# A change to a kernel

A Trainium2 kernel in raw Bass. Each change is traced through the code before it is run; then its result is given, and at the end why.

## The inputs

From the reference program:

~~~python
kernel_name = 'mk_xattn_ffn_d2_seqx_r4_91e8bc'
~~~

The reference program's inputs, by name, type and shape:

~~~text
x: float32 [4, 512, 512]
ctx_1024: float32 [4, 512, 256]
L0_xattn_in_proj_w: float32 [512, 256]
L0_xattn_conv_w: float32 [512, 1, 4]
L0_xattn_conv_b: float32 [512]
L0_xattn_x_proj_w: float32 [48, 512]
L0_xattn_dt_proj_w: float32 [512, 16]
L0_xattn_dt_proj_b: float32 [512]
L0_xattn_A_log: float32 [512, 16]
L0_xattn_D: float32 [512]
L0_ffn_Wr: float32 [512, 32]
L0_ffn_Wg: float32 [32, 512, 352]
L0_ffn_Wu: float32 [32, 512, 352]
L0_ffn_Wd: float32 [32, 352, 512]
L0_ffn_Wsg: float32 [512, 1408]
L0_ffn_Wsu: float32 [512, 1408]
L0_ffn_Wsd: float32 [1408, 512]
L0_ffn_Wse: float32 [512, 1]
L1_xattn_Wq: float32 [512, 512]
L1_xattn_bq: float32 [512]
L1_xattn_Wk: float32 [256, 512]
L1_xattn_bk: float32 [512]
L1_xattn_Wv: float32 [256, 512]
L1_xattn_bv: float32 [512]
L1_xattn_Wkv_dca: float32 [256, 1024]
L1_xattn_bkv_dca: float32 [1024]
L1_xattn_qn_w: float32 [32]
L1_xattn_qn_b: float32 [32]
L1_xattn_kn_w: float32 [32]
L1_xattn_kn_b: float32 [32]
L1_xattn_kn_dca_w: float32 [32]
L1_xattn_kn_dca_b: float32 [32]
L1_xattn_Wo: float32 [512, 512]
L1_xattn_bo: float32 [512]
L1_ffn_router_w: float32 [512, 32]
L1_ffn_router_bias: float32 [32]
L1_ffn_w_gate: float32 [32, 512, 256]
L1_ffn_w_up: float32 [32, 512, 256]
L1_ffn_w_down: float32 [32, 256, 512]
L1_ffn_sw_gate: float32 [512, 512]
L1_ffn_sw_up: float32 [512, 512]
L1_ffn_sw_down: float32 [512, 512]
~~~

## The kernel

This version passes the check below. Parts that the changes do not touch are left out, as marked.

~~~python
from contextlib import ExitStack
import numpy as np
import concourse.bass as bass
from concourse import mybir
F32 = mybir.dt.float32
BF16 = mybir.dt.bfloat16
I32 = mybir.dt.int32
ALU = mybir.AluOpType
ACT = mybir.ActivationFunctionType
AX_X = mybir.AxisListType.X
P = 128
B, S, H = 4, 512, 512
T = B * S
NT = T // P
TB = S // P
# ... lines 16 to 54 left out
    def sb(self, name, shape, dt=F32):
        return self.ctx.enter_context(self.nc.sbuf_tensor(name, shape, dt))
# ... lines 57 to 93 left out
            pool.iota(idx_i[:, :], [[CAP, E]], base=1, channel_multiplier=0).then_inc(filled, 1)
            pool.iota(tile_i[:, :], [[1, 2]], base=0, channel_multiplier=2).then_inc(filled, 1)
            pool.wait_ge(filled, 7)
            pool.affine_select(out=c["ident"][:, :], in_=c["ident"][:, :], compare_op=ALU.not_equal, fill=1.0,
                               base=0, pattern=[[-1, P]], channel_multiplier=1).then_inc(made, 1)
            pool.affine_select(out=tri_all[:, :], in_=tri_all[:, :], compare_op=ALU.is_gt, fill=0.0,
                               base=0, pattern=[[1, P]], channel_multiplier=-1).then_inc(made, 1)
        @block.vector
        def _(dve):
            dve.wait_ge(made, 2)
            dve.wait_ge(filled, 7)
            dve.tensor_copy(c["before_bf"][:, :], tri_all[:, :]).then_inc(cast, 1)
            dve.tensor_copy(c["slot0"][:, :], idx_i[:, :]).then_inc(cast, 1)
            dve.tensor_copy(c["tile_no"][:, :], tile_i[:, :]).then_inc(cast, 1)
def mamba_stage(nc, pl0, c, I, D, x):
    with ExitStack() as ctx:
        pl = Pools(nc, ctx)
        ctx.callback(pl.clear)
        RING = 4
        HB = TB // 2
        N_IT = B * NST
        w_in = pl.sb("w_in", [P, KC, H])
        w_xp = pl.sb("w_xp", [P, KH, XD])
        w_dt = pl.sb("w_dt", [RK, H])
        conv_w = pl.sb("conv_w", [P, TB, CONV])
        conv_b = pl.sb("conv_b", [P, TB])
        dt_b = pl.sb("dt_b", [P, TB])
        a_log = pl.sb("a_log", [P, NST, TB])
        a_neg = pl.sb("a_neg", [P, NST, TB])
        d_col = pl.sb("d_col", [P, TB])
        d_diag = pl.sb("d_diag", [P, TB, P])
        one = pl.sb("one", [P, 1])
# ... lines 126 to 131 stand in the diff
        dt = pl.sb("dt", [P, 2, TB, S])
        du = pl.sb("du", [P, 2, TB, S])
        e1 = pl.sb("e1", [P, TB, S])
        w1 = pl.sb("w1", [P, TB, S])
        gate = pl.sb("gate", [P, TB, S])
        dA = pl.sb("dA", [P, 2, TB, S])
        hs = pl.sb("hs", [P, 2, TB, S])
        hc = pl.sb("hc", [P, 2, TB, S])
        bcst = pl.sb("bcst", [P, RING, 2, S])
        st = pl.sb("st", [P, NT, 6])
        mv = pl.sb("mv", [P, NT, 2])
        ve = pl.sb("ve", [P, NT])
        rs = pl.sb("rs", [P, NT])
        nb = pl.sb("nb", [P, NT])
        ps_y = pl.ps("ps_y", [P, TB, S])
        ps_b = pl.ps("ps_b", [P, HB, S])
        ps_w = pl.ps("ps_w", [P, 2, S])
        sem = {n: pl.sem0("m_" + n) for n in (
# ... lines 150 to 156 stand in the diff
        half = lambda h: slice(h * HB, (h + 1) * HB)
        FILLS = (T + P) // P + 1 + n_zero
        def convolved(b, t):
            return t + 1 if b == 0 else TB * b - HB + t + 1
        with nc.Block() as block:
            @block.sync
            def _(sp):
                def context(b):
                    sp.dma_start(ctxT[:, :, :], I["ctxT"][:, b * S:(b + 1) * S].rearrange("(k p) n -> p k n", p=P))\
                      .then_inc(sem["ctxin"], 16)
                def spread(it):
                    b, n, q = it // NST, it % NST, it % RING
                    if it >= RING:
                        sp.wait_ge(sem["dBu"], 2 * (it - RING + 1))
                        sp.wait_ge(sem["hc"], 2 * (it - RING + 1))
                    for w in range(2):
                        r = b * 2 * NST + w * NST + n
                        sp.dma_start(bcst[:, q, w, :], D["bc"][r:r + 1, :].to_broadcast([P, S])).then_inc(bcin[q], 16)
                def rows_out(b):
                    sp.wait_ge(sem["xdc"], b + 1)
                    sp.dma_start(D["bc"][b * 2 * NST:(b + 1) * 2 * NST, :], xd[RK:XD, :]).then_inc(sem["bcout"], 16)
                    sp.wait_ge(sem["bcout"], 16 * (b + 1))
                sp.dma_start(w_in[:, :, :], I["in_projT"].rearrange("(k p) n -> p k n", p=P)).then_inc(sem["win"], 16)
                context(0)
                for dst, src in ((conv_w[:, :, :], I["conv_w"].rearrange("(t p) j -> p t j", p=P)),
                                 (conv_b[:, :], I["conv_b"]), (dt_b[:, :], I["dt_b"]),
                                 (d_col[:, :], I["d_col"]),
                                 (w_xp[:, :, :], I["x_projT"].rearrange("(k p) n -> p k n", p=P)),
                                 (w_dt[:, :], I["dt_projT"]),
                                 (a_log[:, :, :], I["a_log"].rearrange("p (n t) -> p n t", t=TB))):
                    sp.dma_start(dst, src).then_inc(sem["weights"], 16)
                sp.dma_start(x[:, :, :], I["x"].rearrange("(t p) h -> p t h", p=P)).then_inc(sem["xin"], 16)
# ... lines 189 to 201 left out
            def _(pool):
                def fill(i):
                    wide = bc(c["zeros"][:, :], 1, H // P)
                    if i <= (T + P) // P:
                        r = T + i * P
                        pool.dma_start(D["x0"][r:r + P, :].rearrange("p (c z) -> p c z", z=P), wide).then_inc(sem["zfill"], 16)
                    else:
                        r = (i - (T + P) // P - 1) * P
                        pool.dma_start(D["xs0"][r:r + P, 0:H].rearrange("p (c z) -> p c z", z=P), wide).then_inc(sem["zfill"], 16)
                        pool.dma_start(D["xs0"][r:r + P, H:], c["zeros"][:, 0:XW - H]).then_inc(sem["zfill"], 16)
                pool.wait_ge(sem["ve"], 1)
                pool.tensor_tensor(rs[:, :], ve[:, :], c["minus_half"][:, 0:NT], ALU.pow).then_inc(sem["rs"], 1)
                for it in range(N_IT):
# ... lines 215 to 218 left out
                    for h in range(2):
# ... lines 220 to 224 left out
                        pool.tensor_tensor(hc[:, it % 2, half(h), :], hs[:, it % 2, half(h), :],
                                           bc(bcst[:, q, 1, :], 1, HB), ALU.mult).then_inc(sem["hc"], 1)
                pool.wait_ge(sem["zfill"], 16 * (FILLS + n_zero))
            @block.scalar
            def _(act):
                def padded(b, ts):
                    for t in ts:
                        act.wait_ge(sem["inproj"], TB * b + t + 1)
                        if b == 1:
                            act.wait_ge(sem["tapped"], HB)
                        if b > 0:
                            act.wait_ge(sem["conv"], convolved(b - 1, t if b > 1 else HB - 1))
                        act.activation(xpad[:, t, CONV - 1:], ps_w[:, t % 2, :], ACT.Copy).then_inc(sem["xpadc"], 1)
                def inner(b, ts):
                    for t in ts:
                        if b == 0 and t >= HB:
                            act.wait_ge(sem["tapped"], t - HB + 1)
                            src = e1[:, t, :]
                        else:
                            act.wait_ge(sem["conv"], convolved(b, t))
                            src = ps_w[:, t % 2, :]
# ... lines 246 to 248 left out
                        act.activation(u[:, t, :], src, ACT.Silu, bias=conv_b[:, t:t + 1])\
                           .then_inc(sem["u"], 1)
                def gates(b):
                    act.wait_ge(sem["nb"], 1)
                    act.wait_ge(sem["rs"], 1)
                    if b > 0:
                        act.wait_ge(sem["tr"], TB * b)
                    for t in range(TB):
                        j = b * TB + t
                        act.activation(gate[:, t, :], x[:, j, :], ACT.Silu, scale=rs[:, j:j + 1],
                                       bias=nb[:, j:j + 1]).then_inc(sem["gate"], 1)
                def rows(b):
# ... lines 261 to 263 left out
                    act.activation(xd[:, :], ps_w[0:XD, 0, :], ACT.Copy).then_inc(sem["xdc"], 1)
                def steps(b, ts):
                    for t in ts:
                        act.wait_ge(sem["dtmm"], TB * b + t + 1)
                        if b > 0:
                            act.wait_ge(sem["soft"], TB)
                        if b > 1:
                            act.wait_ge(sem["dtsum"], TB * (b - 1))
                        act.activation(e1[:, t, :], ps_w[:, t % 2, :], ACT.Abs, bias=dt_b[:, t:t + 1])\
                           .then_inc(sem["abs"], 1)
                        act.activation(dt[:, b % 2, t, :], ps_w[:, t % 2, :], ACT.Relu, bias=dt_b[:, t:t + 1])\
                           .then_inc(sem["relu"], 1)
                def powers(b):
                    for t in range(TB):
                        act.wait_ge(sem["abs"], TB * b + t + 1)
                        act.activation(e1[:, t, :], e1[:, t, :], ACT.Exp, scale=-1.0).then_inc(sem["exp"], 1)
                def past_one(b):
                    for t in range(TB):
                        act.wait_ge(sem["exp"], TB * b + t + 1)
                        act.activation(w1[:, t, :], e1[:, t, :], ACT.Identity, bias=one[:, 0:1]).then_inc(sem["onep"], 1)
                def summed(b, ts):
                    for t in ts:
                        act.wait_ge(sem["dtsum"], TB * (b - 1) + t + 1)
                        act.activation(dt[:, b % 2, t, :], ps_w[:, t % 2, :], ACT.Copy).then_inc(sem["dt"], 1)
                def added(b, ts):
                    for t in ts:
                        act.wait_ge(sem["tr"], TB * b + t + 1)
                        act.activation(x[:, b * TB + t, :], ps_w[:, t % 2, :], ACT.Copy).then_inc(sem["xadd"], 1)
                def logs(b):
                    for t in range(TB):
                        act.wait_ge(sem["corr"], TB * b + t + 1)
                        act.activation(w1[:, t, :], w1[:, t, :], ACT.Ln).then_inc(sem["ln"], 1)
                act.wait_ge(sem["weights"], 16 * 7)
                act.activation(a_neg[:, :, :], a_log[:, :, :], ACT.Exp).then_inc(sem["aexp"], 1)
# ... lines 298 to 306 stand in the diff
                for it in range(N_IT):
                    b, n = it // NST, it % NST
                    if b > 0:
                        if n == 3:
                            added(b - 1, (0, 1))
                        if n == 4:
                            added(b - 1, (2, 3))
                    if b < B - 1:
                        if n == 6:
                            padded(b + 1, (0, 1))
                        if n == 7:
                            padded(b + 1, (2, 3))
                        if n == 8:
                            inner(b + 1, (0, 1))
                        if n == 9:
                            inner(b + 1, (2, 3))
                    if n == 10:
                        gates(b)
                    if b < B - 1:
                        if n == 10:
                            rows(b + 1)
                        if n == 11:
                            steps(b + 1, (0, 1))
                        if n == 12:
                            steps(b + 1, (2, 3))
                            powers(b + 1)
                            past_one(b + 1)
                        if n == 14:
                            logs(b + 1)
                        if n == 15:
                            summed(b + 1, range(TB))
                    for h in range(2):
                        if n == 0:
                            act.wait_ge(sem["dt"], TB * b + (h + 1) * HB)
                        if it >= 2:
                            act.wait_ge(sem["scan"], 2 * (it - 2) + h + 1)
                        for t in range(h * HB, (h + 1) * HB):
                            i = act.activation(dA[:, it % 2, t, 1:], dt[:, b % 2, t, 1:], ACT.Exp, scale=a_neg[:, n, t:t + 1])
                        i.then_inc(sem["dA"], 1)
            @block.vector
            def _(dve):
                dve.memset(xpad[:, :, 0:CONV - 1], 0.0).then_inc(sem["pad"], 1)
                dve.memset(dA[:, :, :, 0:1], 0.0).then_inc(sem["diag"], 1)
                dve.memset(one[:, :], 1.0).then_inc(sem["pad"], 1)
                dve.wait_ge(sem["weights"], 16 * 7)
                for t in range(TB):
                    for j in range(CONV):
                        dve.tensor_scalar(c_diag[:, t, j, :], c["ident"][:, :], conv_w[:, t, j:j + 1], None, ALU.mult)\
                           .then_inc(sem["diag"], 1)
                for t in range(TB):
                    dve.tensor_scalar(d_diag[:, t, :], c["ident"][:, :], d_col[:, t:t + 1], None, ALU.mult)\
                       .then_inc(sem["diag"], 1)
                dve.tensor_scalar(minus[:, :], c["ident"][:, :], -1.0, None, ALU.mult).then_inc(sem["diag"], 1)
                dve.wait_ge(sem["aexp"], 1)
                dve.tensor_scalar(a_neg[:, :, :], a_neg[:, :, :], -1.0, None, ALU.mult).then_inc(sem["aneg"], 1)
                def taps():
                    for t in range(HB, TB):
                        dve.wait_ge(sem["xpadc"], t + 1)
                        dve.tensor_scalar(e1[:, t, :], xpad[:, t, 0:S], conv_w[:, t, 0:1], None, ALU.mult).then_inc(sem["tap"], 1)
                        for j in range(1, CONV):
                            dve.wait_ge(sem["tap"], (t - HB) * (CONV - 1) + j)
# ... lines 368 to 377 stand in the diff
                    dve.wait_ge(sem["stats"], 2 * NT)
                    dve.tensor_scalar(ve[:, :], mv[:, :, 1], LN_EPS, None, ALU.add).then_inc(sem["ve"], 1)
                def offsets():
                    dve.wait_ge(sem["rs"], 1)
                    dve.scalar_tensor_tensor(out=nb[:, :], in0=mv[:, :, 0], scalar=-1.0, in1=rs[:, :],
                                             op0=ALU.mult, op1=ALU.mult).then_inc(sem["nb"], 1)
                def corrections(b, ts=range(TB)):
                    for t in ts if b == 0 else ():
                        dve.wait_ge(sem["exp"], TB * b + t + 1)
                        dve.tensor_scalar(w1[:, t, :], e1[:, t, :], 1.0, None, ALU.add).then_inc(sem["onep"], 1)
                    for t in ts:
                        dve.wait_ge(sem["onep"], TB * b + t + 1)
                        dve.scalar_tensor_tensor(out=e1[:, t, :], in0=w1[:, t, :], scalar=-1.0, in1=e1[:, t, :],
                                                 op0=ALU.add, op1=ALU.subtract).then_inc(sem["corr"], 1)
                def softened(ts):
                    for t in ts:
                        dve.wait_ge(sem["ln"], t + 1)
                        dve.tensor_tensor(e1[:, t, :], w1[:, t, :], e1[:, t, :], ALU.subtract).then_inc(sem["soft"], 1)
                def steps(b, ts=range(TB)):
                    for t in ts if b == 0 else ():
                        dve.wait_ge(sem["soft"], TB * b + t + 1)
                        dve.wait_ge(sem["relu"], TB * b + t + 1)
                        dve.tensor_tensor(dt[:, b % 2, t, :], dt[:, b % 2, t, :], e1[:, t, :], ALU.add)\
                           .then_inc(sem["dt"], 1)
                    for t in ts:
                        dve.wait_ge(sem["dt"], TB * b + t + 1)
                        dve.wait_ge(sem["u"], TB * b + t + 1)
                        dve.tensor_tensor(du[:, b % 2, t, :], dt[:, b % 2, t, :], u[:, t, :], ALU.mult)\
                           .then_inc(sem["du"], 1)
                def gated(b):
                    for t in range(TB):
                        dve.wait_ge(sem["gate"], TB * b + t + 1)
                        dve.wait_ge(sem["sum"], 2 * (NST * (b + 1) - 1) + t // HB + 1)
                        dve.tensor_tensor(gate[:, t, :], ps_y[:, t, :], gate[:, t, :], ALU.mult).then_inc(sem["yz"], 1)
                def added(b, ts):
                    for t in ts:
                        dve.wait_ge(sem["tr"], TB * b + t + 1)
                        xt = x[:, b * TB + t, :]
                        dve.tensor_tensor(xt, ps_w[:, t % 2, :], xt, ALU.add).then_inc(sem["xadd"], 1)
                def core(it, halves=range(2)):
                    b, n, q = it // NST, it % NST, it % RING
                    dve.wait_ge(bcin[q], 32 * (it // RING + 1))
                    for h in halves:
                        if it > 0 or h > 0:
                            dve.wait_ge(sem["scan"], 2 * it + h)
                        dve.tensor_tensor(ps_b[:, :, :], du[:, b % 2, half(h), :], bc(bcst[:, q, 0, :], 1, HB), ALU.mult)\
                           .then_inc(sem["dBu"], 1)
                        dve.wait_ge(sem["dBu"], 2 * it + h + 1)
                        dve.wait_ge(sem["dA"], 2 * it + h + 1)
                        if it >= 2:
                            dve.wait_ge(sem["hc"], 2 * (it - 2) + h + 1)
                        dve.tensor_tensor_scan(hs[:, it % 2, half(h), :].rearrange(flat),
                                               dA[:, it % 2, half(h), :].rearrange(flat),
# ... lines 431 to 447 stand in the diff
                        if n == 1:
                            gated(b - 1)
                    if b < B - 1:
                        if n == 13:
                            corrections(b + 1)
                        if n == 15:
                            steps(b + 1)
                    core(it)
                gated(B - 1)
                added(B - 1, range(TB))
            @block.tensor
            def _(pe):
                def project(b, ts):
                    pe.wait_ge(sem["ctxin"], 16 * (b + 1))
                    for t in ts:
                        if b == 0:
                            if t >= 2:
                                pe.wait_ge(sem["xpadc"], t - 1)
                        else:
                            pe.wait_ge(sem["xadd"], TB * (b - 1))
                            if t >= 2:
                                pe.wait_ge(sem["xpadc"], TB * b + t - 1)
                            else:
                                pe.wait_ge(sem["dt"], TB * b)
                        for k in range(KC):
                            i = pe.matmul(ps_w[:, t % 2, :], w_in[:, k, t * P:(t + 1) * P], ctxT[:, k, :],
                                          start=k == 0, stop=k == KC - 1)
                        i.then_inc(sem["inproj"], 1)
                def convolve(b, ts):
                    for t in ts:
                        pe.wait_ge(sem["xpadc"], TB * b + min(t + 3, TB))
                        if t >= 2:
                            pe.wait_ge(sem["u"], TB * b + t - 1)
                        for j in range(CONV):
                            i = pe.matmul(ps_w[:, t % 2, :], c_diag[:, t, j, :], xpad[:, t, j:j + S],
                                          start=j == 0, stop=j == CONV - 1)
                        i.then_inc(sem["conv"], 1)
                def rows(b):
                    pe.wait_ge(sem["u"], TB * (b + 1))
                    for k in range(KH):
                        i = pe.matmul(ps_w[0:XD, 0, :], w_xp[:, k, :], u[:, k, :], start=k == 0, stop=k == KH - 1)
                    i.then_inc(sem["xproj"], 1)
                def steps(b, ts):
                    pe.wait_ge(sem["xdc"], b + 1)
# ... lines 492 to 497 stand in the diff
                    if b > 0:
                        pe.wait_ge(sem["yz"], TB * b)
                    for t in range(TB):
                        i = pe.matmul(ps_y[:, t, :], d_diag[:, t, :], u[:, t, :], start=True, stop=False,
                                      skip_group_check=True)
                    i.then_inc(sem["dterm"], 1)
                def turned(b, ls):
                    for lt in ls:
                        pe.wait_ge(sem["yz"], TB * (b + 1))
                        if lt >= 2:
                            pe.wait_ge(sem["xadd"], TB * b + lt - 1)
                        elif b < B - 1:
                            pe.wait_ge(sem["dt"], TB * (b + 2))
                        else:
                            pe.wait_ge(sem["xadd"], TB * b)
                        if b < B - 1:
                            pe.matmul(ps_w[:, lt % 2, :], c["ident"][:, :], x[:, b * TB + lt, :], start=True, stop=False,
                                      skip_group_check=True)
                        for t in range(TB):
                            if b < B - 1:
                                i = pe.matmul(ps_w[:, lt % 2, t * P:(t + 1) * P], gate[:, t, lt * P:(lt + 1) * P],
                                              c["ident"][:, :], start=False, stop=t == TB - 1, skip_group_check=True)
                            else:
                                i = pe.transpose(ps_w[:, lt % 2, t * P:(t + 1) * P], gate[:, t, lt * P:(lt + 1) * P],
                                                 c["ident"][:, :])
                        i.then_inc(sem["tr"], 1)
                def softplus(b, ts):
                    for t in ts:
                        pe.wait_ge(sem["relu"], TB * (b + 1))
                        pe.wait_ge(sem["corr"], TB * b + t + 1)
                        pe.wait_ge(sem["ln"], TB * b + t + 1)
                        if t >= 2:
                            pe.wait_ge(sem["dt"], TB * b + t - 1)
                        pe.matmul(ps_w[:, t % 2, :], c["ident"][:, :], dt[:, b % 2, t, :], start=True, stop=False)
                        pe.matmul(ps_w[:, t % 2, :], minus[:, :], e1[:, t, :], start=False, stop=False)
                        pe.matmul(ps_w[:, t % 2, :], c["ident"][:, :], w1[:, t, :], start=False, stop=True)\
                          .then_inc(sem["dtsum"], 1)
                def total(it):
                    for h in range(2):
                        pe.wait_ge(sem["hc"], 2 * it + h + 1)
                        for t in range(h * HB, (h + 1) * HB):
# ... lines 539 to 546 left out
                convolve(0, range(HB))
                rows(0)
                steps(0, range(TB))
                through(0)
                for it in range(N_IT):
# ... lines 552 to 558 left out
                    if b < B - 1:
# ... lines 560 to 569 left out
                        if n == 9:
                            steps(b + 1, (0, 1))
                        if n == 10:
                            steps(b + 1, (2, 3))
# ... lines 574 to 578 left out
def select(dve, pause, step, ts, vals, m8, k, W, seg, gt, eq, cnt, cum):
    flat = "p t e -> p (t e)"
    at = slice(ts[0], ts[-1] + 1)
    gt, eq, cum, seg, cnt = gt[:, at, :], eq[:, at, :], cum[:, at, :], seg[:, at, :], cnt[:, at]
    pause()
    for j in ts:
        step(dve.max(m8[:, j, :], vals[:, j, :]), wait=j == ts[-1])
    vals = vals[:, at, :]
    kth = bc(m8[:, at, k - 1], 2, W)
    step(dve.tensor_tensor(gt, vals, kth, ALU.is_gt), wait=False)
    step(dve.tensor_tensor(eq, vals, kth, ALU.is_equal))
    step(dve.tensor_reduce(cnt, gt, AX_X, ALU.add), wait=False)
# ... lines 591 to 595 left out
def route_stage(nc, c, I, D, x, L, route, ahead=None, out=None):
    K, FS = (K0, FS0) if L == 0 else (K1, FS1)
# ... lines 598 to 604 left out
    with ExitStack() as ctx:
        pl = Pools(nc, ctx)
        ctx.callback(pl.clear)
        sb = lambda n, shape, dt=F32: pl.sb(R + n, shape, dt)
# ... lines 609 to 619 left out
        if L == 0:
            st = sb("st", [P, TB, 6])
# ... lines 622 to 642 left out
        earlier = sb("earlier", [P, NT, E], BF16)
# ... lines 644 to 650 left out
        if L == 1:
            bias = route["bias"]
# ... lines 653 to 673 left out
        sem = {n: pl.sem(R + n) for n in (
            "win", "winfirst", "wdin", "wrin", "stats", "ve", "rs", "xn", "tr", "xnT", "logits", "lgT", "back", "lg", "centred", "score", "gate",
            "chain", "sel", "pos", "idx", "g", "u", "sg", "h", "down", "xadd", "eid", "eidout", "iota", "ones", "seg", "xout", "ahead")}
# ... lines 677 to 682 left out
        with nc.Block() as block:
            @block.sync
            def _(sp):
# ... lines 686 to 691 left out
                if L == 0:
# ... lines 693 to 696 left out
                    for b in range(B):
                        sp.wait_ge(sem["xadd"], 1 + TB * (b + 1))
# ... lines 699 to 728 left out
                else:
# ... lines 730 to 735 left out
                    for b in range(B):
                        sp.wait_ge(sem["xadd"], 1 + TB * (b + 1))
# ... lines 738 to 765 left out
            def _(act):
                def turned(b):
                    for t in range(b * TB, (b + 1) * TB):
                        act.wait_ge(sem["tr"], 1 + t + 1)
# ... lines 770 to 797 left out
                if L == 0:
# ... lines 799 to 801 left out
                    act.activation(sc[:, :, :], sc[:, :, :], ACT.Exp).then_inc(sem["score"], 1)
# ... lines 803 to 806 left out
            def _(dve):
# ... lines 808 to 816 left out
                def statistics(b):
                    for j in range(TB):
                        if b > 0:
                            dve.wait_ge(sem["stats"], 1 + 2 * TB * b)
                        dve.bn_stats(st[:, j, :], x[:, b * TB + j, :]).then_inc(sem["stats"], 1)
                    dve.wait_ge(sem["stats"], 1 + 2 * TB * b + TB)
                    for j in range(TB):
                        if b >= 2:
                            dve.wait_ge(sem["xn"], 1 + TB * (b - 1))
                        dve.bn_aggr(mv[:, b % 2, j, :], st[:, j, :]).then_inc(sem["stats"], 1)
                    dve.wait_ge(sem["stats"], 1 + 2 * TB * (b + 1))
                    if b >= 2:
                        dve.wait_ge(sem["rs"], 1 + b - 1)
                    dve.tensor_scalar(ve[:, b % 2, :], mv[:, b % 2, :, 1], LN_EPS, None, ALU.add).then_inc(sem["ve"], 1)
                def normalised(b):
                    if L == 0:
                        dve.wait_ge(sem["rs"], 1 + b + 1)
                    for j in range(TB):
                        t = b * TB + j
                        mean, scale = (mv[:, b % 2, j, 0:1], rs[:, b % 2, j:j + 1]) if L == 0 else \
                            (route["ln"][:, t, 0:1], route["ln"][:, t, 2:3])
                        dve.tensor_scalar(xn[:, t, 0:H], x[:, t, :], mean, scale,
# ... lines 839 to 877 left out
                def add_shared(b):
                    for j in range(TB):
                        dve.wait_ge(sem["down"], 1 + TB * b + j + 1)
                        xt = x[:, b * TB + j, :]
                        if L == 0:
                            dve.scalar_tensor_tensor(out=xt, in0=ps_t[:, j % 2, :], scalar=gate[:, b * TB + j:b * TB + j + 1],
                                                     in1=xt, op0=ALU.mult, op1=ALU.add).then_inc(sem["xadd"], 1)
                        else:
                            dve.tensor_tensor(xt, ps_t[:, j % 2, :], xt, ALU.add).then_inc(sem["xadd"], 1)
                if L == 0:
                    statistics(0)
                for b in range(B):
                    if L == 0 and b + 1 < B:
                        statistics(b + 1)
# ... lines 892 to 906 left out
                else:
                    four = sb_[:, :, :].rearrange("p t (g i) -> p (t g) i", i=GR // 2)
                    for half in (range(0, NT // 2), range(NT // 2, NT)):
# ... lines 910 to 912 left out
                        step(dve.tensor_tensor(sb_[:, at, :], sc[:, at, :], bc(bias[:, :], 1, NT // 2), ALU.add))
# ... lines 914 to 1001 left out
            def _(pe):
                if L == 0:
                    pe.wait_ge(sem["wrin"], 1 + 16)
                def turn(b):
                    for t in range(b * TB, (b + 1) * TB):
# ... lines 1007 to 1011 left out
                        i.then_inc(sem["tr"], 1)
# ... lines 1013 to 1042 left out
                def down(b):
                    pe.wait_ge(sem["h"], 1 + FC * (b + 1))
                    for j in range(TB):
                        pe.wait_ge(sem["xadd"], 1 + (TB * b + j - 1 if j >= 2 else TB * b))
# ... lines 1047 to 1071 left out
def attention_tiles(pl, xnT, x):
# ... lines 1073 to 1093 left out
    for n, shape in (("hw", [P, 6]), ("hb", [P, 1]), ("one", [P, HD]), ("mix", [P, P])):
# ... lines 1095 to 1108 left out
def expert_stage0(nc, c, I, D, x, A, first, xs):
# ... lines 1110 to 1121 left out
    with ExitStack() as ctx:
        pl = Pools(nc, ctx)
# ... lines 1124 to 1147 left out
        wk, bk, wq, bq, kT, kd, dv, hw, hb, one, mix = (A[n] for n in ("wk", "bk", "wq", "bq", "kT0", "kd", "dv", "hw", "hb",
                                                                       "one", "mix"))
# ... lines 1150 to 1157 left out
        sem = {n: pl.sem0("e0_" + n) for n in (
            "in0", "in1", "in2", "row0", "row1", "row2", "row3", "hin", "maskin", "tr", "xsT", "g", "u", "sg", "h", "htr", "hT",
# ... lines 1160 to 1174 left out
        with nc.Block() as block:
# ... lines 1176 to 1195 left out
            def _(pool):
# ... lines 1197 to 1202 left out
                pool.memset(one[:, :], 1.0).then_inc(sem["const"], 1)
# ... lines 1204 to 1241 left out
            def _(act):
# ... lines 1243 to 1247 left out
                def empty(t):
# ... lines 1249 to 1253 left out
                    act.activation(yo[:, t % RING, :], ps_o[:, t % 2, :], ACT.Copy, scale=wrow[:, t % RING, :]).then_inc(sem["yo"], 1)
# ... lines 1255 to 1261 left out
                def keys(j):
                    name = ("KT", j)
                    landed(act, name)
                    emptied(act.activation(kT[:, :, j * P:(j + 1) * P], ps_a[:, bank(name), :].rearrange("p (g s) -> p g s", s=P),
                                           ACT.Identity, bias=one[:, 0:1]), name)
                def dca_keys():
# ... lines 1268 to 1270 left out
                    emptied(act.activation(kdt, ps_a[:, bank(name), 0:NG * B * DCA].rearrange("p (g b s) -> p g b s", g=NG, b=B),
                                           ACT.Identity, bias=hw[:, 5:6], scale=hw[:, 4:5]), name)
# ... lines 1273 to 1286 left out
            def _(dve):
                def turned_rows(t):
                    dve.wait_ge(sem["tr"], t + 1)
# ... lines 1290 to 1334 left out
                def head_in(name):
# ... lines 1336 to 1341 left out
                    bias = bk[0:top, :] if name[0] == "K" else bkd[0:top, :]
                    emptied(dve.tensor_tensor(hd[0:top, n % HR, :, :].rearrange(f3), ps_a[0:top, bank(name), :], bias, ALU.add), name)
# ... lines 1344 to 1414 left out
            def _(pe):
                half = lambda z: slice(z * CAP, (z + 1) * CAP)
                ident = c["ident"]
                def turn_rows(t):
# ... lines 1419 to 1424 left out
                    i.then_inc(sem["tr"], 1)
# ... lines 1426 to 1512 left out
def expert_stage1(nc, c, I, D, x, ends, W, out):
    with ExitStack() as ctx:
        pl = Pools(nc, ctx)
# ... lines 1516 to 1540 left out
        sem = {n: pl.sem("e1_" + n) for n in ("ids", "w0", "w1", "w2", "w3", "ready", "tr", "xsT", "gu", "sg", "h",
# ... lines 1542 to 1547 left out
        with nc.Block() as block:
# ... lines 1549 to 1568 left out
            def _(pool):
# ... lines 1570 to 1581 left out
                def reload(t, q):
                    hold(pool, sem["tr"], 1 + t + 1, c["held"])
# ... lines 1584 to 1600 left out
            def _(act):
# ... lines 1602 to 1605 left out
                def empty(t, q, first=False):
# ... lines 1607 to 1610 left out
                    act.activation(yo[:, q % RING, :], ps_o[:, q % 2, :], ACT.Copy, scale=wrow[:, q % RING, :])\
# ... lines 1612 to 1627 left out
            def _(dve):
                def turned_rows(t, q):
                    dve.wait_ge(sem["tr"], 1 + t + 1)
# ... lines 1631 to 1666 left out
                dve.wait_ge(sem["tr"], 1 + 1)
# ... lines 1668 to 1674 left out
            def _(pe):
                def turn_rows(q, landed_count):
# ... lines 1677 to 1679 left out
                    j.then_inc(sem["tr"], 1)
# ... lines 1681 to 1721 left out
def attention_stage(nc, c, I, D, x, A, ln1, wr1, bias1):
# ... lines 1723 to 1765 left out
    with ExitStack() as ctx:
        pl = Pools(nc, ctx)
        ctx.callback(pl.clear)
        sb = lambda n, shape, dt=F32: pl.sb("a_" + n, shape, dt)
# ... lines 1770 to 1775 left out
        wk, bk, wq, bq, kd, dv, hw, one, mix = (A[n] for n in ("wk", "bk", "wq", "bq", "kd", "dv", "hw", "one", "mix"))
# ... lines 1777 to 1780 left out
        st = sb("st", [P, TB, 6])
# ... lines 1782 to 1802 left out
        sem = {n: pl.sem0("a_" + n) for n in (
            "win", "wvin", "ctx0", "ctx1", "summed", "meaned", "vefirst", "rsfirst",
            "stats", "ve", "rs", "xn", "full0", "full1", "free0", "free1", "cent", "sq", "var", "root", "rstd", "hn",
            "sdmax", "sdsub", "sdexp", "sdsum", "sdinv",
            "pd", "zfill", "s1", "max", "s2", "exp", "add", "acc", "recip", "scaledo", "bias", "last", "lastve", "lastrs", "router")}
        xin = [pl.sem0(f"a_xin{b}") for b in range(B)]
# ... lines 1809 to 1823 left out
        with nc.Block() as block:
            @block.sync
            def _(sp):
# ... lines 1827 to 1829 left out
                def row_in(b):
                    sp.dma_start(x[:, b * TB:(b + 1) * TB, :], D["x0"][b * S:(b + 1) * S, :].rearrange("(t p) h -> p t h", p=P))\
                      .then_inc(xin[b], 16)
# ... lines 1833 to 1847 left out
                for b in range(B):
# ... lines 1849 to 1851 left out
                    with sp.Fori(0, NSLOT1 // (B * P)) as i:
                        slots = D["xs1"][bass.ds((b * (NSLOT1 // (B * P)) + i) * P, P), :]
                        sp.dma_start(slots[:, 0:H].rearrange("p (c z) -> p c z", z=P),
                                     bc(c["zeros"][:, :], 1, H // P)).then_inc(sem["zfill"], 16)
                        sp.dma_start(slots[:, H:], c["zeros"][:, 0:XW - H]).then_inc(sem["zfill"], 16)
                sp.wait_ge(sem["router"], 32)
                sp.wait_ge(sem["zfill"], 32 * (NSLOT1 // P))
            @block.gpsimd
            def _(pool):
# ... lines 1861 to 1878 left out
                def biased(b):
# ... lines 1880 to 1882 left out
                    pool.tensor_tensor(xb, xb, bc(bo[:, :], 1, TB), ALU.add).then_inc(sem["bias"], 1)
                def add_first(G):
                    pool.wait_ge(sem["exp"], 2 * (TB * G + 2))
# ... lines 1886 to 1888 left out
                        .then_inc(sem["add"], 1)
                def add_second(G):
                    pool.wait_ge(sem["exp"], 2 * (TB * G + 3))
                    pool.wait_ge(sem["add"], G + 1)
# ... lines 1893 to 1899 left out
                for b in range(1, B):
                    pool.wait_ge(xin[b], 16)
# ... lines 1902 to 1934 left out
            def _(act):
# ... lines 1936 to 1945 left out
                def keys(b, j):
# ... lines 1947 to 1950 left out
                    emptied(act.activation(kT[b % 2][:, :, j * P:(j + 1) * P],
                                           ps[:, bank(name), :].rearrange("p (g s) -> p g s", s=P), ACT.Identity,
                                           bias=one[:, 0:1]), name)
                def queries(b, j):
# ... lines 1955 to 1959 left out
                    emptied(act.activation(rawq[:, :, j * P:(j + 1) * P],
                                           ps[:, bank(name), :].rearrange("p (g s) -> p g s", s=P), ACT.Identity,
                                           bias=hw[:, 1:2], scale=hw[:, 0:1]), name)
# ... lines 1963 to 1998 left out
                def powers_d(b):
                    act.wait_ge(sem["sdsub"], 2 * (b + 1))
                    act.activation(sd[:, :, :, :], sd[:, :, :, :], ACT.Exp).then_inc(sem["sdexp"], 1)
                def exponentials(i):
# ... lines 2003 to 2006 left out
                    for z in range(2):
                        at = pair_bank(2, i, z)
                        act.wait_ge(sem["s2"], HG * i + 2 * z + 2)
                        act.activation(pt[0:top, i % SLOTS, 2 * z:2 * z + 2, :], ps[0:top, at:at + 2, :], ACT.Exp)\
                           .then_inc(sem["exp"], 1)
# ... lines 2012 to 2086 left out
            def _(dve):
                meant = [0]
                def first_statistics(h):
# ... lines 2090 to 2093 left out
                    for j in two:
                        dve.wait_ge(sem["summed"], j + 1)
                        dve.bn_stats(st[:, j, :], x[:, j, :]).then_inc(sem["stats"], 1)
                    dve.wait_ge(sem["stats"], TB * h + 2)
                    for j in two:
                        dve.bn_aggr(mv[:, 0, j, :], st[:, j, :]).then_inc(sem["stats"], 1)
                    dve.wait_ge(sem["stats"], TB * (h + 1))
                    at = slice(two[0], two[-1] + 1)
                    dve.tensor_scalar(ve[:, at], mv[:, 0, at, 1], LN_EPS, None, ALU.add).then_inc(sem["vefirst"], 1)
                def statistics(b):
                    dve.wait_ge(xsum[b], 16)
                    for j in range(TB):
                        dve.wait_ge(sem["vefirst"], 2)
                        if b > 1:
                            dve.wait_ge(sem["ve"], b - 1)
                        dve.bn_stats(st[:, j, :], x[:, b * TB + j, :]).then_inc(sem["stats"], 1)
                    dve.wait_ge(sem["stats"], 2 * TB * b + TB)
                    for j in range(TB):
                        dve.bn_aggr(mv[:, b % 2, j, :], st[:, j, :]).then_inc(sem["stats"], 1)
                    dve.wait_ge(sem["stats"], 2 * TB * (b + 1))
                    dve.wait_ge(sem["rsfirst"], 2)
                    if b > 1:
                        dve.wait_ge(sem["rs"], b - 1)
                    dve.tensor_scalar(ve[:, :], mv[:, b % 2, :, 1], LN_EPS, None, ALU.add).then_inc(sem["ve"], 1)
# ... lines 2118 to 2127 left out
                def head_in(name):
# ... lines 2129 to 2133 left out
                    bias = {"K": bk, "Q": bq}[name[0]]
                    i = dve.tensor_tensor(hd[:, h % HR, :, :].rearrange(f3), ps[:, bank(name), :], bias[:, :], ALU.add)
# ... lines 2136 to 2195 left out
                def residual(b, j):
                    name = ("WO", b, j)
                    landed(dve, name)
                    dve.wait_ge(sem["bias"], b + 1)
                    xt = x[:, b * TB + j, :]
                    emptied(dve.tensor_tensor(xt, ps[:, bank(name), :], xt, ALU.add), name)
                def measured(b, j):
                    taken(dve, ("WO", b, j))
                    if b > 0:
                        dve.wait_ge(sem["lastve"], b)
                    dve.bn_stats(st1[:, j, :], x[:, b * TB + j, :]).then_inc(sem["last"], 1)
# ... lines 2207 to 2249 left out
                for i in range(NU):
# ... lines 2251 to 2267 left out
                    if n == 2:
# ... lines 2269 to 2272 left out
                        if more:
                            statistics(b + 1)
# ... lines 2275 to 2321 left out
                    if n in (9, 10, 13):
                        maxima(i + LEAD)
                        if b > 0:
                            residual(b - 1, {9: 0, 10: 1, 13: 3}[n])
                            if n == 10:
                                measured(b - 1, 0)
                    if n == 11:
                        shifted(b, 3)
                        maxima(i + LEAD)
                        if b > 0:
                            residual(b - 1, 2)
                            measured(b - 1, 1)
                        inverted(b, 2)
                    if n == 12:
# ... lines 2336 to 2338 left out
                        if b > 0:
                            measured(b - 1, 2)
                    if n == 14:
                        maxima(i + LEAD)
                        if b > 0:
                            measured(b - 1, 3)
# ... lines 2345 to 2352 left out
                for j in range(TB):
                    residual(B - 1, j)
                    if j > 0:
                        measured(B - 1, j - 1)
                measured(B - 1, TB - 1)
                spread(B - 1)
            @block.tensor
            def _(pe):
# ... lines 2361 to 2457 left out
                def vacant(which, i, z):
                    r = pair_no[which, i, z]
                    if r >= 3:
                        kind, u, y = pairs[r - 3]
                        pe.wait_ge(sem["max"] if kind == 1 else sem["exp"], 2 * u + y + 1)
# ... lines 2463 to 2473 left out
                def total(b, g):
# ... lines 2475 to 2478 left out
                    pe.wait_ge(sem["exp"], 2 * TB * (G + 1))
                    for part in range(2):
                        for hh in range(HG):
                            if part == 0:
                                w, src = one[:, :], acc[:, hh, :]
                            else:
                                w, src = one[0:KT, :], pt[0:KT, (TB * G + TB - 1) % SLOTS, hh, :]
# ... lines 2486 to 2624 left out
def program(nc, I, out, upto=9):
    with ExitStack() as ctx:
        pl = Pools(nc, ctx)
# ... lines 2628 to 2640 left out
        with ExitStack() as held:
            shared = Pools(nc, held)
            xnT0 = shared.sb("r0_xnT", [P, B, KH, S])
            A = attention_tiles(shared, xnT0, x)
# ... lines 2645 to 2660 left out
        if upto >= 5:
            route1 = {"ln": ln1, "wr": wr1, "bias": bias1, "scat": pl.sb("scat1", [P, NT, K1], I32), "ends": pl.sb("ends", [1, 1 + E], I32)}
# ... lines 2663 to 2673 left out
def layouts(a):
    f = np.ascontiguousarray
    col = lambda v: f(v.reshape(TB, P).T)
    i = {"x": f(a["x"].reshape(T, H)), "ctxT": f(a["ctx_1024"].reshape(T, DM).T),
         "in_projT": f(a["L0_xattn_in_proj_w"].T), "x_projT": f(a["L0_xattn_x_proj_w"].T),
         "dt_projT": f(a["L0_xattn_dt_proj_w"].T), "conv_w": f(a["L0_xattn_conv_w"].reshape(H, CONV)),
         "conv_b": col(a["L0_xattn_conv_b"]), "dt_b": col(a["L0_xattn_dt_proj_b"]), "d_col": col(a["L0_xattn_D"]),
# ... lines 2681 to 2703 left out
    I = {k: nc.dram_tensor("in_" + k, v.shape, mybir.dt.from_np(v.dtype), kind="ExternalInput").ap()
         for k, v in host.items()}
# ... lines 2706 to 2709 left out
~~~

## The check

Each version is built for the chip and then run in the instruction-level simulator with its race detector on. The run must end, and the outputs must be finite and agree with the reference within bounds. A version can fail by a data race, a semaphore race, a deadlock, NaN or inf, wrong values, a read of memory that it has not written, or a refusal by the build. The simulator fills memory that was never written with NaN and refuses most reads of bytes that still belong to an earlier tile.

## Change 1, to the kernel above

~~~diff
--- before.py
+++ after.py
@@ -126,6 +126,7 @@
         minus = pl.sb("minus", [P, P])
         c_diag = pl.sb("c_diag", [P, TB, CONV, P])
         ctxT = pl.sb("ctxT", [P, KC, S])
+        warm = pl.sb("warm", [P, 1])
         xpad = pl.sb("xpad", [P, TB, S + CONV - 1])
         u = pl.sb("u", [P, TB, S])
         xd = pl.sb("xd", [XD, S])
@@ -150,7 +151,7 @@
             "win", "weights", "xin", "ctxin", "pad", "aexp", "aneg", "diag", "inproj", "xpadc", "conv", "u", "xproj",
             "xdc", "bcout", "bcin0", "bcin1", "bcin2", "bcin3", "dtmm", "abs", "relu", "exp", "onep", "corr", "ln",
             "soft", "dtsum", "dt", "du", "dA", "dBu", "scan", "hc", "dterm", "sum", "stats", "ve", "rs", "nb", "gate", "yz",
-            "tr", "xadd", "zfill", "tap", "tapped")}
+            "tr", "xadd", "warm", "zfill", "tap", "tapped")}
         bcin = [sem[f"bcin{q}"] for q in range(RING)]
         n_zero = NSLOT0 // P
         flat = "p t s -> p (t s)"
@@ -298,9 +299,13 @@
                 act.wait_ge(sem["pad"], 2)
                 padded(0, range(TB))
                 inner(0, range(TB))
+                act.activation(warm[:, :], one[:, :], ACT.Exp).then_inc(sem["warm"], 1)
                 rows(0)
-                steps(0, range(TB))
-                powers(0)
+                for t in range(TB):
+                    act.wait_ge(sem["dtmm"], t + 1)
+                    act.activation(e1[:, t, :], ps_w[:, t % 2, :], ACT.Abs, bias=dt_b[:, t:t + 1]).then_inc(sem["abs"], 1)
+                    act.wait_ge(sem["abs"], t + 1)
+                    act.activation(e1[:, t, :], e1[:, t, :], ACT.Exp, scale=-1.0).then_inc(sem["exp"], 1)
                 logs(0)
                 act.wait_ge(sem["aneg"], 1)
                 act.wait_ge(sem["diag"], 1)
@@ -368,10 +373,16 @@
                             dve.scalar_tensor_tensor(out=e1[:, t, :], in0=xpad[:, t, j:j + S], scalar=conv_w[:, t, j:j + 1],
                                                      in1=e1[:, t, :], op0=ALU.mult, op1=ALU.add)\
                                .then_inc(sem["tap"] if j < CONV - 1 else sem["tapped"], 1)
+                def rectified(ts):
+                    for t in ts:
+                        dve.wait_ge(sem["dtmm"], t + 1)
+                        dve.tensor_scalar(dt[:, 0, t, :], ps_w[:, t % 2, :], dt_b[:, t:t + 1], 0.0, ALU.add, ALU.max)\
+                           .then_inc(sem["relu"], 1)
+                def measured(js):
+                    dve.wait_ge(sem["xin"], 16)
+                    for j in js:
+                        dve.bn_stats(st[:, j, :], x[:, j, :]).then_inc(sem["stats"], 1)
                 def statistics():
-                    dve.wait_ge(sem["xin"], 16)
-                    for j in range(NT):
-                        dve.bn_stats(st[:, j, :], x[:, j, :]).then_inc(sem["stats"], 1)
                     dve.wait_ge(sem["stats"], NT)
                     for j in range(NT):
                         dve.bn_aggr(mv[:, j, :], st[:, j, :]).then_inc(sem["stats"], 1)
@@ -431,17 +442,21 @@
                                                ps_b[:, :, :].rearrange(flat), 0.0, ALU.mult, ALU.add)\
                            .then_inc(sem["scan"], 1)
                 taps()
-                statistics()
+                measured(range(0, 12))
                 for h in range(2):
+                    rectified(range(h * HB, (h + 1) * HB))
                     corrections(0, range(h * HB, (h + 1) * HB))
-                offsets()
                 for h in range(2):
                     softened(range(h * HB, (h + 1) * HB))
                     steps(0, range(h * HB, (h + 1) * HB))
                     dve.wait_ge(sem["du"], (h + 1) * HB)
                     core(0, [h])
+                measured(range(12, NT))
+                statistics()
                 for it in range(1, N_IT):
                     b, n = it // NST, it % NST
+                    if it == 3:
+                        offsets()
                     if b > 0:
                         if n == 0:
                             dve.wait_ge(sem["du"], TB * (b + 1))
@@ -492,6 +507,7 @@
                     for t in ts:
                         if t >= 2:
                             pe.wait_ge(sem["relu"], TB * b + t - 1)
+                            pe.wait_ge(sem["abs"], TB * b + t - 1)
                         pe.matmul(ps_w[:, t % 2, :], w_dt[:, t * P:(t + 1) * P], xd[0:RK, :], start=True, stop=True)\
                           .then_inc(sem["dtmm"], 1)
                 def through(b):
~~~

### Trace

1. The diff by hunk.
 - Hunk 1: new SBUF tile `warm` [P, 1].
 - Hunk 2: new semaphore `warm`.
 - Hunk 3, ACT: an Exp of `one` into `warm`; for b = 0, `steps` and `powers` become one loop of Abs from `ps_w[:, t % 2, :]` into `e1`, then Exp in place. ACT's Relu for b = 0 goes.
 - Hunk 4, DVE: `rectified` computes the Relu from `ps_w` into `dt[:, 0, t, :]` and increments `relu`; `measured` takes the `bn_stats` out of `statistics`.
 - Hunk 5, DVE: new order, with `measured(0..11)` first, `rectified` and `corrections` by halves, `measured(12..15)` and `statistics()` after `core(0)`, `offsets()` at it = 3.
 - Hunk 6, PE: `steps` waits on `abs` as well as `relu`.

2. The new tile. `warm` is 4 bytes a partition, so no space sum is needed. It reads `one`, which DVE writes by `dve.memset(one[:, :], 1.0).then_inc(sem["pad"], 1)`. ACT has already passed `act.wait_ge(sem["pad"], 2)`, and the printed `pad` increments are exactly two, so both memsets are complete. Nothing reads `warm` back. The semaphore comes from `pl.sem0` like its neighbours and has no waiter. This hunk is harmless.

3. The ACT loop by hand. At t = 0 it waits dtmm >= 1, Abs writes `e1[0]`, waits abs >= 1, Exp rewrites `e1[0]` and exp becomes 1. At t = 3 it waits dtmm >= 4, then abs >= 4. Does Abs overwrite `e1[2]` and `e1[3]` while the tap sums there are still needed? `inner(0)` reads them into `u`; PE `rows(0)` waits u >= 4, ACT then copies `xd`, and PE `steps(0)` waits xdc >= 1 before dtmm can rise. All readers of the taps are done.

4. Operands of `rectified`: `dve.tensor_scalar(dt[:, 0, t, :], ps_w[:, t % 2, :], dt_b[:, t:t + 1], 0.0, ALU.add, ALU.max)`. One PSUM tensor input, a [P, 1] fp32 scalar, an immediate and an fp32 SBUF output are legal for VectorE. `dt_b` is covered by DVE's earlier wait of `weights` >= 112. The value max(x + bias, 0) equals the Relu that it replaces. The first reader of `dt[:, 0, t, :]` is DVE `steps(0)`, which still waits `sem["relu"]` >= t + 1, so the same-engine read-after-write has its semaphore.

5. Overwriting of `ps_w`. PE at t = 2 rewrites bank 0 after relu >= 1 and abs >= 1; at t = 3 it rewrites bank 1 after relu >= 2 and abs >= 2. Both readers of each bank are then covered. The next writer is `project(1)`, which waits dt >= 4; dt 4 follows relu 4, and through soft, ln, corr, onep and exp also abs 4. PE never writes under either reader.

6. Can increments of `relu` from two engines meet one wait? DVE supplies 1 to 4, ACT 5 to 16. ACT's fifth needs dtmm >= 5, PE's fifth needs `project(1)`, and that needs dt >= 4, which DVE issues after its own wait of relu >= 4. For b = 1, t = 2, PE waits relu >= 5 and abs >= 5, both from ACT. The two sources are separated, so no semaphore race arises.

7. Deadlock over the halves. DVE finishes `taps()`, then `measured(range(0, 12))` waits only for xin >= 16, a load that SP issues without any condition on DVE in the printed lines. `rectified(0, 1)` needs dtmm 1 and 2, which have no relu wait. `corrections(0, (0, 1))` needs exp 2, which ACT reaches from dtmm 2. `rectified(2, 3)` needs dtmm 3 and 4, whose waits are relu 1, 2 and abs 1, 2. All are available. `logs(0)` follows corr 1 to 4, and `softened` follows ln. This chain runs through.

8. Delayed statistics. Pool waits `sem["ve"]` >= 1 before its first `hc`. Does DVE need `hc` before it gives ve? `core(0, [h])` has its hc wait only under `if it >= 2`, and `dA` for it = 0 comes from ACT without Pool. So DVE reaches `measured(12..15)`: stats goes 12 to 16, the waits of 16 and then 32 are met, and ve rises. Core 2 needs hc 1 and 2, which Pool then produces. `offsets()` at it = 3 waits rs >= 1, which Pool has issued before any hc. ACT needs nb at n = 10, later than DVE's it = 3 in dependency. `x` is not altered before b = 1, n = 3. No cycle.

9. `offsets` reads `mv` and `rs`: `mv` was covered by DVE's wait of stats >= 32 inside `statistics`, and `rs` by its own wait. The move drops no wait.

10. Who reads bank t % 2 of `ps_w`, and when? ACT: `act.wait_ge(sem["dtmm"], t + 1)` and Abs from `ps_w[:, t % 2, :]`. DVE: `dve.wait_ge(sem["dtmm"], t + 1)` and the tensor_scalar from the same slice. One slice is 512 fp32, a whole 2 KiB bank on all four quadrants. Formerly Abs and Relu both ran on ACT, in one queue. Does any line now order the two reads? ACT waits on dtmm and its own abs; DVE waits on dtmm alone, and neither waits for relu or abs of the other before its read.

11. Running it: with DVE finished with its twelve `bn_stats`, dtmm = 1 releases both engines into bank 0 at once. If DVE is late, at t = 1 ACT may already be finished, but PE's `steps` for t = 2 waits abs >= 1 and relu >= 1, so both engines are brought together: dtmm = 3 releases ACT for t = 2, and DVE only after `corrections(0, (0, 1))`, which needs exp 2. ACT's Abs of t = 2 and DVE's `rectified` of t = 2 are still unordered in either direction. The overlap is possible at each t.

12. Are two reads harmless? For plain bytes they do not conflict. For PSUM the Trainium skill's page "PSUM — Partial Sum Buffer" says that ScalarE and VectorE on one bank and quadrant at once raise a collision, reads against reads included, with wrong data for the reader. The check counts a PSUM bank conflict among data races. Whether the simulator's detector treats a pair of reads this way is not shown by any printed line, which leaves a real doubt.

13. Weighing. Values, waits, semaphores and space all close. The one remaining fault is the unordered pair of reads by ACT and DVE from the same `ps_w` bank, four times over, released by the same `dtmm` value. The forecast is a PSUM bank conflict, reported as a data race; if the detector ignores read pairs, the version should pass.

Verdict before the run: it fails with a data race (chance of passing: 42 in 100).

### Result

The version failed with a data race.

~~~text
PsumBankConflict: PSUM bank conflict (core 0): Activation READ(ps_w) and the earlier DVE READ(ps_w) both use PSUM bank 6, partitions 0-31, and nothing orders them: the earlier instruction is DVE instruction #49 and engine Activation is only synchronized with DVE instructions through #36.
Prior Instruction I-1784 : DVE TensorScalarPtr wait:S[m_dtmm]>=1 out=[dt.float32@dt_set:[[4096, 128], [1, 512]]] in=[dt.float32@ps_w_set:[[1024, 128], [1, 512]], dt.float32@dt_b_set:[[4, 128], [1, 1]], 0] op0=AluOpType.add reverse0=False op1=AluOpType.max reverse1=False apply_transpose=False is_tensor_scalar_addr=False is_scalar_tensor_tensor=False is_tensor_tensor_scan=False negate_second_output=False  update:S[m_relu]++1
Current Instruction I-1012 : ACT Activation wait:S[m_dtmm]>=1 out=[dt.float32@e1_set:[[2048, 128], [1, 512]]] in=[dt.float32@ps_w_set:[[1024, 128], [1, 512]], dt.float32@dt_b_set:[[4, 128], [1, 1]], 1, 0] func=ActivationFunctionType.Abs  update:S[m_abs]++1
~~~

## Trying a fix

Step 10 found it. The two reads are DVE instruction #49, the TensorScalarPtr of `rectified`, and the Activation Abs, both released by `m_dtmm` >= 1 into PSUM bank 6. A wait of DVE on `abs` >= t + 1 orders each of the four pairs.

~~~diff
--- before.py
+++ after.py
@@ -377,4 +377,5 @@
                     for t in ts:
                         dve.wait_ge(sem["dtmm"], t + 1)
+                        dve.wait_ge(sem["abs"], t + 1)
                         dve.tensor_scalar(dt[:, 0, t, :], ps_w[:, t % 2, :], dt_b[:, t:t + 1], 0.0, ALU.add, ALU.max)\
                            .then_inc(sem["relu"], 1)
~~~

Every DVE read now follows ACT's Abs of the same bank, and the next Abs there needs PE's rewrite, which waits for `relu`. No cycle arises: Abs needs only dtmm and, through PE, earlier relu and abs counts. Each abs increment follows ACT's own wait for the previous one, so no semaphore race is expected. The remaining risk is a later fault, hidden so far by the early stop, in the moved statistics or in left-out lines. Chance of passing: 88 in 100.

The patched version passed the check.

The pass confirms that waiting for `abs` orders the reads and that the moved statistics stand in the simulator; the patched version was not run on a chip. It cures the fault and gives up the overlap of Abs and Relu at one t. "Each abs increment follows ACT's own wait for the previous one" is false beyond b = 0: `steps(1, ...)` has no such wait. DVE's waits still hold: they count only 1 to 4, and the fifth abs increment comes after them, through dtmm 5 and PE's `project(1)`, which waits dt >= 4.

## Why change 1 failed

The deciding rule is that ScalarE and VectorE on one PSUM bank and quadrant at once collide, reads against reads included. The message reports such an unordered pair of reads, and the Trainium skill's page "PSUM — Partial Sum Buffer" gives the rule and adds that colliding reads return wrong data. The passing kernel ran Abs and Relu for b = 0 one after the other on ACT, so both reads were by one engine. A chip would be harmed whenever the reads overlap (not run).

The trace in hindsight. The forecast was right, by the right cause. Step 10 decided it, and step 12 supplied the rule; both hold. Rechecked: the two `pad` increments, DVE's relu 1 to 4 and ACT's 5 to 16, the stats waits of 16 and 32, and the `hc` waits of 1 and 2 at it = 2. The result settles step 12's doubt: the detector does object to a pair of reads. Steps 5 to 8 found no further fault. The patched version's pass supports them for its order of waits, in the simulator only.

To carry over. When a change puts two accesses to one PSUM bank and quadrant on different engines, check that a chain of waits orders them. A shared wait on the producer does not, and two reads by different engines already conflict.
